# A change to a kernel

A Trainium2 kernel in raw Bass. Each change is traced through the code before it is run; then its result is given, and at the end why.

## The inputs

From the reference program:

~~~python
kernel_name = 'mk_conv_attn_hybrid_d2_conv_nchw256_7611d1'
~~~

The reference program's inputs, by name, type and shape:

~~~text
x: float32 [4, 256, 64, 64]
L0_conv_w_off: float32 [18, 256, 3, 3]
L0_conv_b_off: float32 [18]
L0_conv_w_conv: float32 [256, 256, 3, 3]
L0_conv_gamma: float32 [256]
L0_conv_beta: float32 [256]
L1_attn_w_qkv: float32 [768, 256]
L1_attn_b_qkv: float32 [768]
L1_attn_rel_pos: float32 [8, 127]
L1_attn_w_out: float32 [256, 256]
L1_attn_b_out: float32 [256]
L1_ffn_router_w: float32 [8, 256]
L1_ffn_w1: float32 [8, 256, 256]
L1_ffn_b1: float32 [8, 256]
L1_ffn_w2: float32 [8, 256, 256]
L1_ffn_b2: float32 [8, 256]
~~~

## The kernel

This version passes the check below. Parts that the changes do not touch are left out, as marked.

~~~python
from contextlib import ExitStack
import concourse.bass as bass
from concourse import mybir
F32 = mybir.dt.float32
I32 = mybir.dt.int32
ALU = mybir.AluOpType
ACT = mybir.ActivationFunctionType
AX_X = mybir.AxisListType.X
P = 128
B, C, H, W = 4, 256, 64, 64
HALVES = C // P
N = H * W
TAPS = 9
OFFS = 2 * TAPS
OPAD = 32
PADW = W + 2
ENTRIES = PADW * PADW
CORNERS = 4
CHUNK = 512
IMG_CHUNKS = N // CHUNK
TILES = B * IMG_CHUNKS
PXT = CHUNK // P
# ... lines 23 to 27 left out
E = 8
# ... lines 29 to 31 left out
STEP_TILES = -(-(TOP_K * N + E * (P - 1)) // (P * IMG_CHUNKS))
EXPERT_TILES = STEP_TILES * IMG_CHUNKS
def upto(value, top):
    return value if isinstance(value, int) else value.with_bounds(min_val=0, max_val=top)
def at_least(eng, semaphore, value):
    if not isinstance(value, int) or value > 0:
        eng.wait_ge(semaphore, value)
# ... lines 39 to 48 left out
def sample_table_stage(nc, x, w_off, b_off, table, keep, const):
# ... lines 50 to 52 left out
    ROUNDS = 2
    STATS = N // CHUNK
    x_v = x.rearrange("b (h p) y x -> b p h (y x)", p=P)
    table_v = table.rearrange("(b y x) (s c) -> b y x s c", b=B, y=PADW, s=CORNERS)
    with ExitStack() as ctx:
# ... lines 58 to 64 left out
        padded = sb("padded", [P, HALVES, PADW, PADW])
        tok = sb("tok", [P, 2, GROUP_TILES, C])
        zero = sb("zero", [P, CORNERS * C])
        group = sb("group", [P, P])
        base = sb("base", [P, ROUNDS, PXT, 4, OFFS])
# ... lines 70 to 97 left out
        dve_gate, pool_gate, sp_gate = sem("dve_gate"), sem("pool_gate"), sem("sp_gate")
# ... lines 99 to 117 left out
        def images(eng, body):
            with eng.Fori(0, B // 2 - 1) as pair:
                body(pair, 0, 2)
                body(pair, 1, 2)
            body(B // 2 - 1, 0, 1)
            body(B // 2 - 1, 1, 0)
        @block.sync
        def _(sp):
            sp.dma_start(ident[:, :], const["ident_c"]).then_inc(const_in, 16)
            sp.dma_start(group[:, :], const["group_c"]).then_inc(const_in, 16)
            sp.dma_start(base[:, :, :, :, :].rearrange("p a b c d -> p (a b c d)"),
# ... lines 129 to 141 left out
            for y, s0, s1 in rows:
                for b in range(B):
                    sp.dma_start(tv[b, y, :, s0 * C:s1 * C],
                                 zero[0:PADW, 0:(s1 - s0) * C]).then_inc(border_out, 16)
            for dy in range(2):
                y0 = 1 - dy
                for xx, s0, s1 in ((PADW - 1, 2 * dy, 2 * dy + 2), (0, 2 * dy, 2 * dy + 1),
                                   (PADW - 2, 2 * dy + 1, 2 * dy + 2)):
                    for b in range(B):
                        sp.dma_start(tv[b, y0:y0 + H, xx, s0 * C:s1 * C],
                                     zero[0:H, 0:(s1 - s0) * C]).then_inc(border_out, 16)
            def write_image(pair, par, more):
                b = pair * 2 + par
                image = b if isinstance(b, int) else sp.snap(upto(b, B - 1))
                for g in range(GROUPS):
                    sp.wait_ge(tok_ready, b * (GROUPS * 4) + 4 * (g + 1))
                    sp.sem_inc(sp_gate, 1)
# ... lines 159 to 166 left out
                if more == 2:
                    sp.wait_ge(turned, b * 16 + 16)
                    sp.wait_ge(padded_ready, b * HALVES + HALVES)
                    sp.sem_inc(sp_gate, 1)
                    behind = b + 2 if isinstance(b, int) else sp.snap(upto(b + 2, B - 1))
# ... lines 172 to 174 left out
            for i in range(2):
                sp.wait_ge(table_out[i], 16 * 8 * 2 * B)
            sp.wait_ge(border_out, 16 * 9 * B)
            sp.wait_ge(boff_in, 64)
        @block.gpsimd
        def _(pool):
            pool.memset(boff[:, :], 0.0).then_inc(boff_zero, 1)
            pool.memset(power[:, :], -0.5).then_inc(set_up, 1)
            pool.memset(zero[:, :], 0.0).then_inc(set_up, 1)
            pool.memset(woff[:, :, :, OFFS:OPAD], 0.0).then_inc(set_up, 1)
            pool.memset(padded[:, :, :, :], 0.0).then_inc(set_up, 1)
# ... lines 186 to 189 left out
            def pad_image(pair, par, more):
                b = pair * 2 + par
                at_least(pool, off_ready, b * 2)
                for h in range(HALVES):
                    pool.wait_ge(normed, b * 2 + h + 1)
                    pool.sem_inc(pool_gate, 1)
                    pool.tensor_copy(padded[:, h, 1:H + 1, 1:W + 1],
# ... lines 197 to 202 left out
        def _(dve):
# ... lines 204 to 207 left out
            def normalize(pair, par):
# ... lines 209 to 216 left out
                dve.sem_inc(dve_gate, 1)
# ... lines 218 to 236 left out
            def place_samples(pair, par, more):
# ... lines 238 to 241 left out
                image = upto(b, B - 1)
# ... lines 243 to 246 left out
                for r in range(ROUNDS):
                    here = ps_pos[:, r, :].rearrange("p (q j o) -> p q j o", q=PXT, j=4)[:, :, :, 0:OFFS]
                    dve.wait_ge(off_turned, b * 2 + r + 1)
                    dve.tensor_tensor(pos[:, :, :, :], here, base[:, r, :, :, :], ALU.add).then_inc(pos_taken, 1)
# ... lines 251 to 281 left out
        def _(act):
            act.wait_ge(boff_in, 64)
            def copy_image(pair, par, more):
                b = pair * 2 + par
                for g in range(GROUPS):
                    at_least(act, table_out[g % 2], (b * 2 + g // 2) * 128)
# ... lines 288 to 298 left out
        def _(pe):
# ... lines 300 to 305 left out
            def image(pair, par, more):
# ... lines 307 to 322 left out
                for r in range(ROUNDS):
                    pe.wait_ge(off_kept, b * 2)
                    pe.wait_ge(padded_ready, b * 2 + 2)
                    for h in range(HALVES):
                        for t in range(TAPS):
                            ky, kx = t // 3, t % 3
                            for j in range(4):
                                y = 8 * (4 * r + j) + ky
                                last = pe.matmul(ps_off[OPAD * j:OPAD * (j + 1), r, :], woff[:, h, t, :],
                                                 padded[:, h, y:y + 8, kx:kx + W],
# ... lines 333 to 344 left out
def conv_stage(nc, w_conv, gamma, beta, table, conv, keep):
# ... lines 346 to 356 left out
    with ExitStack() as ctx:
# ... lines 358 to 378 left out
        sp_gate = sem("conv_sp_gate")
# ... lines 380 to 404 left out
        def _(sp):
# ... lines 406 to 412 left out
            with sp.Fori(0, TILES // 2) as k:
                for par in range(2):
                    at = sp.snap(k * (2 * CHUNK) + par * CHUNK)
                    sp.wait_ge(conv_kept, k * 2 + par + 1)
                    sp.sem_inc(sp_gate, 1)
                    sp.dma_start(conv_v[:, :, bass.ds(at, CHUNK)], conv_sb[:, par, :, :])\
# ... lines 419 to 422 left out
        def _(pool):
            pool.memset(power[:, :], -0.5).then_inc(bn_step, 1)
            def step(s, par, k):
                pool.wait_ge(idx_ready, s + 1)
                for g in range(GATHERS):
                    if not isinstance(s, int) or s * GATHERS + g >= RING:
                        pool.wait_ge(mixed, s * GATHERS + g - RING + 1)
                        pool.sem_inc(pool_gate, 1)
                    q, t = slot_of(g)
                    pool.indirect_dma_start(rows[:, g % RING, :], None, table,
                                            bass.IndirectOffsetOnAxis(idx[:, par, q * TAPS + t:q * TAPS + t + 1], 0))\
# ... lines 434 to 438 left out
        def _(act):
            def conv_copy(par, n):
                act.wait_ge(conv_ready, n + 1)
                if not isinstance(n, int) or n >= 2:
                    act.wait_ge(conv_out[par], (n // 2) * 16 if isinstance(n, int) else upto(n >> 1, TILES) * 16)
                act.activation(conv_sb[:, par, :, :].rearrange("p m n -> p (m n)"),
                               ps_conv[:, par, :, :].rearrange("p m n -> p (m n)"), ACT.Copy).then_inc(conv_kept, 1)
            def step(s, par, k):
                act.wait_ge(idx_ready, s + 1)
                def file(n):
                    act.wait_ge(turned, s * NPAIR + n + 1)
                    half, t = n // TAPS, n % TAPS
                    if n == 0 and (not isinstance(s, int) or s >= 2):
# ... lines 452 to 455 left out
                for n in range(NPAIR):
                    for g in (2 * n, 2 * n + 1):
                        q, t = slot_of(g)
                        act.wait_ge(rows_in[g % RING], (s * (GATHERS // RING) + g // RING + 1) * 16)
                        if not isinstance(s, int) or s * NPAIR + n >= MIX:
# ... lines 461 to 466 left out
                    if n == 4 and (not isinstance(s, int) or s >= 2):
# ... lines 468 to 474 left out
        def _(dve):
# ... lines 476 to 484 left out
            def step(s, par, k):
                for n in range(NPAIR):
# ... lines 487 to 504 left out
                    if n == 2:
                        load_indices(upto((s + 1) & (TILES - 1), TILES - 1) if not isinstance(s, int) else s + 1,
                                     1 - par)
                    if n == 6 and (not isinstance(s, int) or s >= 2):
                        count(s - 2, par, s - 2 if isinstance(s, int) else upto(s - 2, TILES - 1))
# ... lines 510 to 526 left out
        def _(pe):
            pe.wait_ge(weights_in, 16 * (TAPS + 2))
            def product(s, par, kc):
                t, h = kc // HALVES, kc % HALVES
                pe.wait_ge(filed, s * NPAIR + TAPS + t + 1)
                if kc == 0 and (not isinstance(s, int) or s >= 2):
# ... lines 533 to 538 left out
            def step(s, par, k):
                for n in range(NPAIR):
                    pe.wait_ge(mixed, s * GATHERS + 2 * n + 2)
                    if not isinstance(s, int) or s * NPAIR + n >= MIX:
# ... lines 543 to 551 left out
                    if not isinstance(s, int) or s >= 1:
# ... lines 553 to 556 left out
def token_stage(nc, x, conv, d, out, keep):
    ident, bn_scale, bn_shift = keep["ident"], keep["bn_scale"], keep["bn_shift"]
    SUBS = CHUNK // P
    STEPS = TILES
    T_STEP, T_IMG = STEP_TILES, EXPERT_TILES
    T_ALL = T_IMG * B
    RING = 3
    assert T_STEP % RING == 0
    HID_LAG, OUT_LAG, STORE_LAG = 1, 2, 4
    SCATTER = 16 * TOP_K * SUBS
    REGION = N + P
    BUFFER = E * REGION
    x_v = x.rearrange("b (h p) y x -> b p h (y x)", p=P)
    conv_v = conv.rearrange("(h p) (b n) -> b p h n", p=P, b=B)
# ... lines 571 to 573 left out
    slots = nc.dram_tensor("slots", (2 * BUFFER, C), F32, kind="Internal").ap()
    results = [nc.dram_tensor(f"results{i}", (T_IMG * P, C), F32, kind="Internal").ap() for i in range(2)]
    base = nc.dram_tensor("firsts", (STEPS, P, SUBS * C), F32, kind="Internal").ap()
    with ExitStack() as ctx:
# ... lines 578 to 603 left out
        zero = sb("c_zero", [P, C])
# ... lines 605 to 637 left out
        place = sb("place", [P, SUBS, E])
# ... lines 639 to 643 left out
        row_hist = sb("row_hist", [P, STEPS, TOP_K * SUBS])
        gate_hist = sb("gate_hist", [P, STEPS, TOP_K * SUBS])
        pad_f = sb("pad_f", [P, E])
        pad_idx = sb("pad_idx", [P, E], I32)
# ... lines 648 to 655 left out
        ids = sb("ids", [1, OUT_LAG + T_ALL + T_STEP + E])
        packing = sb("packing", [1, 2, IMG_CHUNKS + 1, E])
        words_f = sb("words_f", [1, 2, IMG_CHUNKS + 1])
        words = sb("words", [1, 2, STEPS + 1], I32)
        row_in = sb("row_in", [1, T_ALL], I32)
        w1_of = sb("w1_of", [1, T_ALL], I32)
# ... lines 662 to 670 left out
        acc = sb("acc", [P, SUBS, C])
# ... lines 672 to 677 left out
        py = ps("py", [P, CHUNK])
# ... lines 679 to 729 left out
        padded = sem("padded")
        pads_out = sem("pads_out")
        table_order = sem("table_order")
        table_ready = sem("table_ready")
# ... lines 734 to 744 left out
        acc_in = sem("acc_in")
        acc_half = sem("acc_half")
        acc_done = sem("acc_done")
        out_turned = sem("out_turned")
        out_kept = sem("out_kept")
        stored = sem("stored")
        sp_gate, dve_gate, pool_gate = sem("c_sp_gate"), sem("c_dve_gate"), sem("c_pool_gate")
        pe_gate, act_gate = sem("c_pe_gate"), sem("c_act_gate")
# ... lines 753 to 755 left out
        def steps(eng, step, flush=None):
            for img in range(B + 2):
                i0 = img * IMG_CHUNKS
                if img == B + 1 and flush is not None:
                    flush()
                step(i0, 0, img)
                with eng.Fori(0, IMG_CHUNKS // 2 - 1) as k:
                    step(k * 2 + (i0 + 1), 1, img)
                    step(k * 2 + (i0 + 2), 0, img)
                step(i0 + IMG_CHUNKS - 1, 1, img)
        def has_front(i):
            return not isinstance(i, int) or i + 1 < STEPS
        def has_input(i):
            return not isinstance(i, int) or i + 2 < STEPS
        def has_routes(i, att):
            return not (isinstance(i, int) and i == 0) if att else isinstance(i, int) and i == STEPS
        def starts_image(i):
            return isinstance(i, int) and i % IMG_CHUNKS == 0
        def expert_of(eng, m):
            at = m if isinstance(m, int) else upto(m, STEPS)
            loaded = {}
            def who(t, lag):
                w, j = divmod(t - lag + OUT_LAG, E)
                if w not in loaded:
                    at_ap = words[0:1, w, at:at + 1] if isinstance(at, int) else words[0:1, w, bass.ds(at, 1)]
                    loaded[w] = eng.value_load(at_ap, min_val=0, max_val=8 ** E - 1)
                return upto((loaded[w] >> (3 * j)) & (E - 1), E - 1)
            return who
        def stages(img):
            return img < B, 1 <= img <= B, img >= 2
        def columns(eng, i):
            if isinstance(i, int):
                return i % IMG_CHUNKS * CHUNK + SHIFT, (i + 1) % IMG_CHUNKS * CHUNK
            return (eng.snap(upto((i & (IMG_CHUNKS - 1)) * CHUNK + SHIFT, N - BODY)),
# ... lines 790 to 800 stand in the diff
                body, rest = columns(sp, nxt)
                image = nxt // IMG_CHUNKS if isinstance(nxt, int) else sp.snap(upto(nxt >> 3, B - 1))
                at_least(sp, x_turned, turned)
                sp.sem_inc(sp_gate, 1)
                for src, dst in ((x_v, xl), (conv_v, yl)):
                    sp.dma_start(dst[:, par, :, 0:BODY], src[image, :, :, bass.ds(body, BODY)])\
                      .then_inc(loads_in[par], 16)
                    sp.dma_start(dst[:, par, :, BODY:CHUNK], src[image, :, :, bass.ds(rest, REST)])\
                      .then_inc(loads_in[par], 16)
            load(0, 0, 0)
# ... lines 811 to 818 left out
            sp.dma_start(rel.rearrange("p (h k) -> p h k", k=WIN),
                         bass.AP(d["rel_rev"].tensor, 0, [[1, WIN], [2 * WIN - 1, HEADS], [1, WIN]]))\
# ... lines 821 to 831 left out
            load(1, 1, 0)
            for h in range(HALVES):
                rows = slice(h * P, (h + 1) * P)
                sp.dma_start(w2[:, h, :, :], d["w_2"][:, rows, :].rearrange("e p n -> p e n")).then_inc(experts_in, 16)
            sp.dma_start(b1[:, :, :].rearrange("p e h -> p (e h)"), d["b_1"])\
              .then_inc(experts_in, 16)
# ... lines 838 to 845 stand in the diff
                    e = sp.value_load(w1_of[0:1, entry], min_val=0, max_val=E - 1)
                    at_least(sp, hid_ready, g - RING + 1)
# ... lines 848 to 854 stand in the diff
                    else:
                        image = img - 1
                        row = sp.snap(upto((g - image * T_IMG) * P, (T_IMG - 1) * P))
                    sp.wait_ge(y_kept, g + 1)
                    sp.sem_inc(sp_gate, 1)
                    r = (t - STORE_LAG) % RING
                    sp.dma_start(results[image % 2][bass.ds(row, P), :], ys[:, r, :]).then_inc(ys_out[r], 16)
# ... lines 862 to 883 stand in the diff
                    sp.sem_inc(sp_gate, 1)
                    sp.dma_start(base[which, :, :], first[:, :]).then_inc(first_out, 16)
                if com:
                    body, rest = columns(sp, c)
                    sp.wait_ge(out_kept, (c + 1) * 2)
                    sp.sem_inc(sp_gate, 1)
                    sp.dma_start(out_v[img - 2, :, :, bass.ds(body, BODY)], final[:, :, 0:BODY]).then_inc(stored, 16)
# ... lines 891 to 897 stand in the diff
                sp.wait_ge(loads_in[par], 64 * (STEPS // 2 + 1))
            sp.wait_ge(first_out, 16 * STEPS)
            for r in range(RING):
                sp.wait_ge(ys_out[r], 16 * (T_ALL // RING))
        @block.gpsimd
        def _(pool):
# ... lines 904 to 907 left out
            pool.memset(zero[:, :], 0.0).then_inc(tables, 1)
# ... lines 909 to 917 left out
            def scatter(i, par):
                pool.wait_ge(placed, i + 1)
                pool.sem_inc(pool_gate, 1)
                for u in range(SUBS):
                    for k in range(TOP_K):
                        pool.indirect_dma_start(
                            slots, bass.IndirectOffsetOnAxis(scat_idx[:, par, k, u:u + 1], 0),
                            tok[:, par, u, :], None).then_inc(scattered[par], 16)
# ... lines 926 to 941 left out
            add_x(1, 1)
            add_bo(0, 0)
            inverse_root(0, 1)
# ... lines 945 to 958 stand in the diff
                    add_x(i + 2, par)
                if com:
                    if isinstance(c, int) and c % IMG_CHUNKS == 0:
                        all_results(img - 1)
                    pool.wait_ge(cidx_ready, c + 1)
                    pool.sem_inc(pool_gate, 1)
                    for u in range(SUBS):
                        for k in range(TOP_K):
# ... lines 967 to 972 stand in the diff
                    at_least(pool, first_out, i * 16)
                    pool.tensor_tensor(first[:, :], res[:, par, :, :].rearrange("p u c -> p (u c)"),
                                       tok[:, par, :, :].rearrange("p u c -> p (u c)"), ALU.add)\
# ... lines 976 to 982 stand in the diff
                pool.wait_ge(scattered[par], SCATTER * (STEPS // 2))
            pool.wait_ge(pads_out, 16 * E * B)
        @block.scalar
        def _(act):
# ... lines 987 to 991 left out
            def relu(i, par):
                act.wait_ge(loads_in[par], (half_of(i) + 1) * 64)
                for h in range(HALVES):
# ... lines 995 to 1008 stand in the diff
                    e = who(t, HID_LAG)
                    for f in range(HALVES):
                        last = act.activation(hid_t[:, (par + t + 1) % 2, f, :], ph[:, f * P:(f + 1) * P], ACT.Gelu,
                                              bias=b1[:, e, f:f + 1])
                    last.then_inc(hid_kept, 1)
            def keep_x(j):
                act.wait_ge(x_turned, j + 1)
                at_least(act, bo_added, j)
# ... lines 1017 to 1020 left out
            def keep_q(j):
                act.wait_ge(q_ready, j + 1)
                at_least(act, scored, j * SUBS)
# ... lines 1024 to 1046 left out
            keep_q(0)
            keep_k(0)
            keep_x(1)
            def step(i, par, img):
# ... lines 1051 to 1056 stand in the diff
                    exp_scores(i, 0)
                if has_routes(i, att):
                    exp_logits(i - 1)
                if front:
# ... lines 1061 to 1075 stand in the diff
                if front:
                    keep_k(i + 1)
                slot(1)
                if att:
                    keep_probs(i, 0)
                slot(2)
                if att:
                    keep_probs(i, 1)
                slot(3)
                slot(4)
# ... lines 1086 to 1088 left out
                slot(5)
                slot(6)
                if com:
                    for v in range(2):
                        act.wait_ge(out_turned, c * 2 + v + 1)
                        at_least(act, stored, c * 32)
# ... lines 1095 to 1097 left out
                if att and has_input(i):
                    keep_x(i + 2)
                slot(7)
                if att:
                    act.wait_ge(n2_turned, i + 1)
                    act.activation(tok_t[:, :, :].rearrange("p h n -> p (h n)"), ga_all, ACT.Copy).then_inc(n2_kept, 1)
                slot(8)
# ... lines 1105 to 1111 stand in the diff
            dve.wait_ge(weights_in, 16 * WEIGHTS)
            dve.wait_ge(tables, TABLES)
# ... lines 1114 to 1121 stand in the diff
                    at_least(dve, ys_out[r], (m * (T_STEP // RING) + (t - OUT_LAG) // RING) * 16)
                    dve.tensor_tensor(ys[:, r, :], py[:, 0:C], b2[:, who(t, OUT_LAG), :], ALU.add)\
                       .then_inc(y_kept, 1)
            def places(i, par, img):
                def chained(ins):
                    ins.then_inc(place_order, 1)
                    dve.wait_ge(place_order, porder.next(i))
                def over_u(a):
                    return a.unsqueeze(1).broadcast_to([P, SUBS, E])
                def over_e(a):
                    return a[:, :].unsqueeze(2).broadcast_to([P, SUBS, E])
                porder.begin()
                dve.wait_ge(ranked, i + 1)
                before_ = pf[:, 0:SUBS * E].rearrange("p (u e) -> p u e", e=E)
                chained(dve.tensor_tensor(place[:, :, :], before_, over_u(filled[:, :]), ALU.add))
                dve.tensor_tensor(filled[:, :], filled[:, :], pf[:, 64:64 + E], ALU.add)
                chained(dve.tensor_tensor(place[:, :, :], place[:, :, :], over_u(region[:, img % 2, :]), ALU.add))
                chained(dve.tensor_tensor(place[:, :, :], place[:, :, :], sel[:, :, :], ALU.mult))
                dve.tensor_reduce(high[:, :], place[:, :, :], AX_X, ALU.max)
                chained(dve.tensor_reduce(both[:, :], place[:, :, :], AX_X, ALU.add))
                dve.tensor_tensor(is_high[:, :, :], place[:, :, :], over_e(high), ALU.is_equal)
                chained(dve.tensor_tensor(both[:, :], both[:, :], high[:, :], ALU.subtract))
                chained(dve.tensor_tensor(sel[:, :, :], sel[:, :, :], is_high[:, :, :], ALU.subtract))
                hist = i if isinstance(i, int) else upto(i, STEPS - 1)
                dve.tensor_tensor(weighed[:, :, :], is_high[:, :, :], comb[:, :, :], ALU.mult)
                chained(dve.tensor_tensor(comb[:, :, :], sel[:, :, :], comb[:, :, :], ALU.mult))
                dve.tensor_reduce(gate_hist[:, hist, 0:SUBS], weighed[:, :, :], AX_X, ALU.add)
                dve.tensor_reduce(gate_hist[:, hist, SUBS:2 * SUBS], comb[:, :, :], AX_X, ALU.add)
                at_least(dve, scattered[par], half_of(i) * SCATTER)
                for k, rows in enumerate((high, both)):
                    dve.tensor_copy(row_hist[:, hist, k * SUBS:(k + 1) * SUBS], rows[:, :])
                    last = dve.tensor_scalar(scat_idx[:, par, k, :], rows[:, :], -1.0, None, ALU.add)
                last.then_inc(placed, 1)
                porder.end()
            def tile_table(img):
# ... lines 1157 to 1162 left out
                at_least(dve, pads_out, 16 * E * img)
                dve.tensor_tensor(pad_f[:, :], filled[:, :], row_id[:, :], ALU.add)
                chained(dve.tensor_scalar(gap[:, :], filled[:, :], float(P - 1), None, ALU.add))
                dve.tensor_scalar(pad_idx[:, :], pad_f[:, :], first_row, None, ALU.add).then_inc(padded, 1)
# ... lines 1167 to 1184 left out
                own = ids[:, OUT_LAG + img * T_IMG:OUT_LAG + (img + 1) * T_IMG]
# ... lines 1186 to 1196 left out
                for w in range(2):
                    for j in range(IMG_CHUNKS + 1):
# ... lines 1199 to 1202 left out
                n = img * IMG_CHUNKS
                dve.tensor_copy(words[:, :, n:n + IMG_CHUNKS + 1], words_f[:, :, :]).then_inc(table_ready, 1)
# ... lines 1205 to 1211 left out
            def norm_stats(nth, j, rows, ordered):
# ... lines 1213 to 1215 left out
                dve.sem_inc(dve_gate, 1)
# ... lines 1217 to 1262 left out
            def shift(i, v):
                last_step = isinstance(i, int) and i % IMG_CHUNKS == IMG_CHUNKS - 1
# ... lines 1265 to 1294 left out
            def route(i):
                dve.wait_ge(route_exp, i + 1)
                routed_on(i, dve.tensor_reduce(rsum[:, :], rexp[:, :, :], AX_X, ALU.add))
                routed_on(i, dve.reciprocal(rsum[:, :], rsum[:, :]))
                routed_on(i, dve.tensor_tensor(rprob[:, :, :], rexp[:, :, :], over_e(rsum), ALU.mult))
                mine = rprob[:, :, :].unsqueeze(3).broadcast_to([P, SUBS, E, E])
                other = rprob[:, :, :].unsqueeze(2).broadcast_to([P, SUBS, E, E])
                before_ = lower[:, :].rearrange("p (e f) -> p e f", f=E).unsqueeze(1).broadcast_to([P, SUBS, E, E])
                routed_on(i, dve.tensor_tensor(same[:, :, :, :], other, mine, ALU.is_equal))
                dve.tensor_tensor(more[:, :, :, :], other, mine, ALU.is_gt)
                routed_on(i, dve.tensor_tensor(same[:, :, :, :], same[:, :, :, :], before_, ALU.mult))
                routed_on(i, dve.tensor_tensor(more[:, :, :, :], more[:, :, :, :], same[:, :, :, :], ALU.add))
                routed_on(i, dve.tensor_reduce(rank[:, :, :], more[:, :, :, :], AX_X, ALU.add))
                routed_on(i, dve.tensor_scalar(sel[:, :, :], rank[:, :, :], 1.5, None, ALU.is_lt))
                routed_on(i, dve.tensor_tensor(chosen[:, :, :], sel[:, :, :], rprob[:, :, :], ALU.mult))
                routed_on(i, dve.tensor_reduce(rsum[:, :], chosen[:, :, :], AX_X, ALU.add))
                routed_on(i, dve.tensor_scalar(rsum[:, :], rsum[:, :], 1e-12, None, ALU.max))
                routed_on(i, dve.reciprocal(rsum[:, :], rsum[:, :]))
                dve.tensor_tensor(comb[:, :, :], chosen[:, :, :], over_e(rsum), ALU.mult).then_inc(comb_ready, 1)
                rorder.end()
            def step(i, par, img):
# ... lines 1316 to 1331 stand in the diff
                if com:
                    which = c if isinstance(c, int) else upto(c, STEPS - 1)
                    dve.tensor_copy(cgate[:, par, :], gate_hist[:, which, :])
                    mine = (P, TOP_K * SUBS, E)
                    ins = dve.tensor_tensor(region_of[:, :, :], row_hist[:, which, :].unsqueeze(2).broadcast_to(mine),
# ... lines 1337 to 1340 left out
                                      shrink[:, img % 2, :].unsqueeze(1).broadcast_to(mine), ALU.mult)\
                       .then_inc(cidx_order, 1)
                    dve.wait_ge(cidx_order, 3 * c + 2)
                    dve.tensor_reduce(shift_by[:, :], region_of[:, :, :], AX_X, ALU.add).then_inc(cidx_order, 1)
# ... lines 1345 to 1359 stand in the diff
                if front:
# ... lines 1361 to 1368 stand in the diff
                    dve.wait_ge(acc_in, (c + 1) * 16)
                    for u in range(SUBS):
                        dve.wait_ge(got_in[u], (c + 1) * 32)
                        dve.scalar_tensor_tensor(acc[:, u, :], got[:, 0, u, :], cgate[:, par, u:u + 1], acc[:, u, :],
                                                 ALU.mult, ALU.add).then_inc(acc_half, 1)
                    for u in range(SUBS):
                        dve.wait_ge(acc_half, c * SUBS + u + 1)
                        dve.scalar_tensor_tensor(acc[:, u, :], got[:, 1, u, :], cgate[:, par, SUBS + u:SUBS + u + 1],
                                                 acc[:, u, :], ALU.mult, ALU.add).then_inc(acc_done, 1)
                slot(5)
# ... lines 1379 to 1382 left out
                slot(6)
                if att:
                    at_least(dve, scattered[par], half_of(i) * SCATTER)
                    normalize(1, i, res[:, par, :, :], lambda u: tok[:, par, u, :], n2_ready)
                    border.end()
                slot(7)
                if att and has_input(i):
                    first_stats(i + 2)
                if routes and not new_image:
                    places(i - 1, 1 - par, img)
                slot(8)
                if att and has_input(i):
                    first_norm(i + 2)
# ... lines 1396 to 1402 stand in the diff
            pe.wait_ge(weights_in, 16 * WEIGHTS)
            pe.matmul(ga[:, 0, :], flip, rel, start=True, stop=True).then_inc(bias_turned, 1)
            pe.wait_ge(tables, TABLES)
# ... lines 1406 to 1420 stand in the diff
                    r = (t - HID_LAG) % RING
                    for f in range(HALVES):
                        for h in range(HALVES):
# ... lines 1424 to 1430 stand in the diff
                    e = who(t, OUT_LAG)
                    for f in range(HALVES):
                        last = pe.matmul(py[:, 0:C], hid_t[:, (par + t) % 2, f, :], w2[:, f, e, :],
                                         start=(f == 0), stop=(f == HALVES - 1))
                    last.then_inc(y_ready, 1)
            def turn_x(j, par):
                pe.wait_ge(summed, j + 1)
                at_least(pe, v_kept, j)
# ... lines 1439 to 1486 left out
            def count_before(i):
                pe.wait_ge(comb_ready, i + 1)
                chosen_by = sel[:, :, :].rearrange("p u e -> p (u e)")
                pe.matmul(pf[:, 0:SUBS * E], strict[:, :], chosen_by, start=True, stop=False)
                for u in range(1, SUBS):
                    pe.matmul(pf[:, u * E:SUBS * E], ones[:, :], chosen_by[:, 0:(SUBS - u) * E],
                              start=False, stop=(u == SUBS - 1))
                for u in range(SUBS):
                    last = pe.matmul(pf[:, 64:64 + E], ones[:, :], sel[:, u, :], start=(u == 0), stop=(u == SUBS - 1))
                last.then_inc(ranked, 1)
# ... lines 1497 to 1500 left out
            make_v(0)
            turn_x(1, 1)
            def step(i, par, img):
# ... lines 1504 to 1509 stand in the diff
                    at_least(pe, n2_kept, i)
                    score(i, 0)
                if front:
                    turn_normed(i + 1)
                    make_q(i + 1)
                if att:
# ... lines 1516 to 1532 stand in the diff
                slot(1)
                if att:
                    pe.wait_ge(shifted, 2 * i + 2)
                    turn_probs(i, 0)
                slot(2)
# ... lines 1538 to 1543 stand in the diff
                    pe.wait_ge(p_kept, (i + 1) * SUBS)
                    pe.wait_ge(v_kept, i + 1)
                    for w in range(WINS):
                        for g in range(PAIRS):
# ... lines 1548 to 1554 left out
                slot(5)
# ... lines 1556 to 1563 left out
                slot(6)
                if com:
                    for v in range(2):
                        pe.wait_ge(acc_done, c * SUBS + 2 * v + 2)
                        at_least(pe, out_kept, c * 2 + v)
                        if routes:
                            pe.wait_ge(placed if new_image else route_in, i)
                        for h in range(HALVES):
                            for u in (2 * v, 2 * v + 1):
                                at = h * 256 + (u % 2) * P
                                last = turn(pf[:, at:at + P], acc[:, u, h * P:(h + 1) * P])
                        last.then_inc(out_turned, 1)
                if att and has_input(i):
                    turn_x(i + 2, par)
                slot(7)
                if routes and not new_image:
                    if com:
                        pe.wait_ge(out_kept, (c + 1) * 2)
                    count_before(i - 1)
# ... lines 1583 to 1588 left out
                slot(8)
                if att:
                    pe.wait_ge(n2_kept, i + 1)
                    if com:
                        pe.wait_ge(out_kept, (c + 1) * 2)
                    if routes:
                        pe.wait_ge(placed, i)
                    for u in range(SUBS):
                        for h in range(HALVES):
                            last = pe.matmul(pf[:, 128 + u * E:128 + (u + 1) * E], tok_t[:, h, u * P:(u + 1) * P],
                                             wr[:, h, :], start=(h == 0), stop=(h == HALVES - 1))
                    last.then_inc(routed, 1)
# ... lines 1601 to 1607 stand in the diff
        "ident": ctx.enter_context(nc.sbuf_tensor("ident", [P, P], F32)),
        "bn_scale": ctx.enter_context(nc.sbuf_tensor("bn_scale", [P, HALVES], F32)),
        "bn_shift": ctx.enter_context(nc.sbuf_tensor("bn_shift", [P, HALVES], F32)),
    }
def gather_buffers(nc, ctx):
    return {
        "idx_all": ctx.enter_context(nc.sbuf_tensor("idx_all", [P, B, 2, 4, PXT, TAPS], I32)),
        "wts_all": ctx.enter_context(nc.sbuf_tensor("wts_all", [P, B, 2, 4, PXT, TAPS, CORNERS], F32)),
    }
def constants():
# ... lines 1618 to 1621 left out
    base = np.zeros((P, 2, PXT, 4, TAPS, 2), np.float32)
    base[..., 0] = 2 * (16 * r + 4 * j + q) + p // W + t // 3 - 1
    base[..., 1] = p % W + t % 3 - 1 + 0 * (r + q + j)
# ... lines 1625 to 1632 left out
    return {
# ... lines 1634 to 1641 left out
        "base_c": base.reshape(P, -1),
# ... lines 1643 to 1646 left out
def build(nc, d, out):
    with ExitStack() as ctx:
        table = nc.dram_tensor("table", (B * ENTRIES, CORNERS * C), F32, kind="Internal").ap()
        conv = nc.dram_tensor("conv_raw", (C, B * N), F32, kind="Internal").ap()
# ... lines 1651 to 1684 left out
def kernel(**inputs):
# ... lines 1686 to 1691 left out
    out = nc.dram_tensor("out", (B, C, H, W), F32, kind="ExternalOutput").ap()
# ... lines 1693 to 1695 left out
~~~

## The check

Each version is built for the chip and then run in the instruction-level simulator with its race detector on. The run must end, and the outputs must be finite and agree with the reference within bounds. A version can fail by a data race, a semaphore race, a deadlock, NaN or inf, wrong values, a read of memory that it has not written, or a refusal by the build. The simulator fills memory that was never written with NaN and refuses most reads of bytes that still belong to an earlier tile.

## Change 1, to the kernel above

~~~diff
--- before.py
+++ after.py
@@ -790,11 +790,15 @@
                     eng.snap(upto(((i + 1) & (IMG_CHUNKS - 1)) * CHUNK, N - REST)))
         def half_of(i):
             return i // 2 if isinstance(i, int) else upto(i >> 1, STEPS)
-        def tile(m, t, lag):
+        def tile(m, t, lag, old=False):
             g = m * T_STEP + t - lag
-            if isinstance(m, int) and not 0 <= g < T_ALL:
+            if isinstance(m, int) and (not 0 <= g < T_ALL or m % IMG_CHUNKS == 0 and old != (t < lag)):
                 return None
             return g
+        def due(t, i):
+            if not starts_image(i):
+                return (t,)
+            return {6: (0, 1, 2, 3), 7: (4, 5), 8: (6, 7, 8)}.get(t, ())
         @block.sync
         def _(sp):
             def load(nxt, par, turned):
@@ -838,8 +842,8 @@
             sp.dma_start(b2[:, :, :].rearrange("p e n -> p (e n)"), d["b_2"].partition_broadcast(P))\
               .then_inc(experts_in, 16)
             load(2, 0, 1)
-            def expert_slot(m, t, img):
-                g = tile(m, t, 0)
+            def expert_slot(m, t, img, old=False):
+                g = tile(m, t, 0, old)
                 if g is not None:
                     entry = slice(g, g + 1) if isinstance(g, int) else bass.ds(upto(g, T_ALL - 1), 1)
                     row = sp.value_load(row_in[0:1, entry], min_val=0, max_val=2 * BUFFER - P)
@@ -848,7 +852,7 @@
                     sp.sem_inc(sp_gate, 1)
                     sp.dma_start(xs[:, t % RING, :], slots[bass.ds(row, P), :]).then_inc(xs_in[t % RING], 16)
                     sp.dma_start(w1[:, t % RING, :, :], w1_v[e, :, :, :]).then_inc(xs_in[t % RING], 16)
-                g = tile(m, t, STORE_LAG)
+                g = tile(m, t, STORE_LAG, old)
                 if g is not None:
                     if isinstance(g, int):
                         image, row = g // T_IMG, g % T_IMG * P
@@ -862,22 +866,25 @@
             def step(i, par, img):
                 att, exp, com = stages(img)
                 m, c = i - IMG_CHUNKS, i - 2 * IMG_CHUNKS
+                if exp and starts_image(i):
+                    for t in range(STORE_LAG):
+                        expert_slot(m, t, img, old=True)
+                if att and has_input(i):
+                    load((i + 3) & (STEPS - 1), 1 - par, i + 2)
+                if com:
+                    which = c if isinstance(c, int) else sp.snap(upto(c, STEPS - 1))
+                    at_least(sp, out_turned, c * 2)
+                    sp.sem_inc(sp_gate, 1)
+                    sp.dma_start(acc[:, :, :].rearrange("p u c -> p (u c)"), base[which, :, :]).then_inc(acc_in, 16)
                 if exp and isinstance(m, int) and m % IMG_CHUNKS == 0:
                     sp.wait_ge(table_ready, img)
                     for half in range(2):
                         sp.wait_ge(scattered[half], SCATTER * (IMG_CHUNKS // 2) * img)
                     sp.wait_ge(pads_out, 16 * E * img)
                     sp.sem_inc(sp_gate, 1)
-                if com:
-                    which = c if isinstance(c, int) else sp.snap(upto(c, STEPS - 1))
-                    at_least(sp, out_turned, c * 2)
-                    sp.sem_inc(sp_gate, 1)
-                    sp.dma_start(acc[:, :, :].rearrange("p u c -> p (u c)"), base[which, :, :]).then_inc(acc_in, 16)
                 for t in range(T_STEP):
                     if exp:
                         expert_slot(m, t, img)
-                    if t == 1 and att and has_input(i):
-                        load((i + 3) & (STEPS - 1), 1 - par, i + 2)
                 if att:
                     which = i if isinstance(i, int) else sp.snap(upto(i, STEPS - 1))
                     sp.wait_ge(first_ready, i + 1)
@@ -891,7 +898,7 @@
                     sp.dma_start(out_v[img - 2, :, :, bass.ds(rest, REST)], final[:, :, BODY:CHUNK]).then_inc(stored, 16)
             def flush():
                 for t in range(STORE_LAG):
-                    expert_slot(STEPS, t, B + 1)
+                    expert_slot(STEPS, t, B + 1, old=True)
             steps(sp, step, flush)
             sp.wait_ge(stored, 32 * STEPS)
             for par in range(2):
@@ -945,14 +952,6 @@
             def step(i, par, img):
                 att, exp, com = stages(img)
                 c = i - 2 * IMG_CHUNKS
-                new_image = isinstance(i, int) and i % IMG_CHUNKS == 0
-                if new_image and exp:
-                    scatter(i - 1, 1 - par)
-                if exp and isinstance(i, int) and i % IMG_CHUNKS == 0:
-                    pool.wait_ge(padded, img)
-                    for e in range(E):
-                        pool.indirect_dma_start(slots, bass.IndirectOffsetOnAxis(pad_idx[:, e:e + 1], 0),
-                                                zero[:, :], None).then_inc(pads_out, 16)
                 if att and has_front(i):
                     add_bo(i + 1, 1 - par)
                 if att and has_input(i):
@@ -967,6 +966,13 @@
                             pool.indirect_dma_start(got[:, k, u, :], None, results[img % 2],
                                                     bass.IndirectOffsetOnAxis(cidx[:, par, k * SUBS + u:k * SUBS + u + 1], 0))\
                                 .then_inc(got_in[u], 16)
+                if starts_image(i) and exp:
+                    scatter(i - 1, 1 - par)
+                if exp and isinstance(i, int) and i % IMG_CHUNKS == 0:
+                    pool.wait_ge(padded, img)
+                    for e in range(E):
+                        pool.indirect_dma_start(slots, bass.IndirectOffsetOnAxis(pad_idx[:, e:e + 1], 0),
+                                                zero[:, :], None).then_inc(pads_out, 16)
                 if att:
                     inverse_root(1, i)
                     pool.wait_ge(n2_ready, i + 1)
@@ -976,7 +982,7 @@
                         .then_inc(first_ready, 1)
                     if has_input(i):
                         inverse_root(0, i + 2)
-                    if not new_image:
+                    if not starts_image(i):
                         scatter(i - 1, 1 - par)
             steps(pool, step)
             for par in range(2):
@@ -995,14 +1001,14 @@
                     last = act.activation(yl[:, par, h, :], yl[:, par, h, :], ACT.Relu,
                                           bias=bn_shift[:, h:h + 1], scale=bn_scale[:, h:h + 1])
                 last.then_inc(relued, 1)
-            def expert_slot(m, t, par, who):
-                g = tile(m, t, 0)
+            def expert_slot(m, t, par, who, old=False):
+                g = tile(m, t, 0, old)
                 if g is not None:
                     act.wait_ge(xs_turned, g + 1)
                     at_least(act, hid_ready, g - 1)
                     act.activation(xs_t[:, (par + t) % 2, :, :].rearrange("p h n -> p (h n)"), pt[:, 0:C],
                                    ACT.Copy).then_inc(xs_kept, 1)
-                g = tile(m, t, HID_LAG)
+                g = tile(m, t, HID_LAG, old)
                 if g is not None:
                     act.wait_ge(hid_ready, g + 1)
                     at_least(act, y_ready, g - 1)
@@ -1051,6 +1057,21 @@
                 att, exp, com = stages(img)
                 front = att and has_front(i)
                 m, c = i - IMG_CHUNKS, i - 2 * IMG_CHUNKS
+                who = expert_of(act, m) if exp else None
+                if exp and starts_image(i):
+                    for t in range(OUT_LAG):
+                        expert_slot(m, t, par, who, old=True)
+                    who = None
+                def slot(place):
+                    nonlocal who
+                    if not exp:
+                        return
+                    for t in due(place, i):
+                        if who is None:
+                            act.wait_ge(table_ready, img)
+                            act.sem_inc(act_gate, 1)
+                            who = expert_of(act, m)
+                        expert_slot(m, t, par, who)
                 if front:
                     keep_normed(i + 1)
                 if att:
@@ -1061,15 +1082,6 @@
                     keep_q(i + 1)
                 if att and has_input(i):
                     relu(i + 2, par)
-                who = None
-                if exp:
-                    if isinstance(m, int) and m % IMG_CHUNKS == 0:
-                        act.wait_ge(table_ready, img)
-                        act.sem_inc(act_gate, 1)
-                    who = expert_of(act, m)
-                def slot(t):
-                    if exp:
-                        expert_slot(m, t, par, who)
                 slot(0)
                 if att:
                     exp_scores(i, 1)
@@ -1105,7 +1117,7 @@
             def flush():
                 who = expert_of(act, STEPS)
                 for t in range(OUT_LAG):
-                    expert_slot(STEPS, t, 0, who)
+                    expert_slot(STEPS, t, 0, who, old=True)
             steps(act, step, flush)
         @block.vector
         def _(dve):
@@ -1114,8 +1126,8 @@
             dve.wait_ge(experts_in, 16 * EXPERTS)
             forder, border = Tally(FRONT_K), Tally(BACK_K)
             rorder, porder, torder = Tally(ROUTE_K), Tally(PLACE_K), Tally(TABLE_K)
-            def expert_slot(m, t, par, who):
-                g = tile(m, t, OUT_LAG)
+            def expert_slot(m, t, par, who, old=False):
+                g = tile(m, t, OUT_LAG, old)
                 if g is not None:
                     dve.wait_ge(y_ready, g + 1)
                     r = (t - OUT_LAG) % RING
@@ -1316,16 +1328,27 @@
                 att, exp, com = stages(img)
                 front = att and has_front(i)
                 m, c = i - IMG_CHUNKS, i - 2 * IMG_CHUNKS
+                who = expert_of(dve, m) if exp else None
+                if exp and starts_image(i):
+                    for t in range(OUT_LAG):
+                        expert_slot(m, t, par, who, old=True)
+                    who = None
+                def slot(place):
+                    nonlocal who
+                    if not exp:
+                        return
+                    for t in due(place, i):
+                        if who is None:
+                            dve.wait_ge(table_ready, img)
+                            dve.sem_inc(dve_gate, 1)
+                            who = expert_of(dve, m)
+                        expert_slot(m, t, par, who)
                 if att:
                     border.begin()
                     shift(i, 0)
                 routes, new_image = has_routes(i, att), starts_image(i)
                 if routes:
                     take_logits(i - 1)
-                if routes and new_image:
-                    route(i - 1)
-                    places(i - 1, 1 - par, img - 1)
-                    tile_table(img - 1)
                 if att:
                     divide(i, 0)
                     shift(i, 1)
@@ -1345,15 +1368,6 @@
                     dve.wait_ge(cidx_order, 3 * c + 3)
                     dve.tensor_tensor(cidx[:, par, :], row_hist[:, which, :], shift_by[:, :], ALU.subtract)\
                        .then_inc(cidx_ready, 1)
-                who = None
-                if exp:
-                    if isinstance(m, int) and m % IMG_CHUNKS == 0:
-                        dve.wait_ge(table_ready, img)
-                        dve.sem_inc(dve_gate, 1)
-                    who = expert_of(dve, m)
-                def slot(t):
-                    if exp:
-                        expert_slot(m, t, par, who)
                 slot(0)
                 if att:
                     divide(i, 1)
@@ -1361,8 +1375,11 @@
                     keep_k(i + 1)
                 slot(1)
                 slot(2)
-                if routes and not new_image:
+                if routes:
                     route(i - 1)
+                if routes and new_image:
+                    places(i - 1, 1 - par, img - 1)
+                    tile_table(img - 1)
                 slot(3)
                 slot(4)
                 if com:
@@ -1396,7 +1413,7 @@
             def flush():
                 who = expert_of(dve, STEPS)
                 for t in range(OUT_LAG):
-                    expert_slot(STEPS, t, 0, who)
+                    expert_slot(STEPS, t, 0, who, old=True)
             steps(dve, step, flush)
         @block.tensor
         def _(pe):
@@ -1406,15 +1423,15 @@
             pe.wait_ge(experts_in, 16 * EXPERTS)
             def turn(dst, src):
                 return pe.matmul(dst, src, ident[:, :], is_transpose=True, start=True, stop=True)
-            def expert_slot(m, t, par, who):
-                g = tile(m, t, 0)
+            def expert_slot(m, t, par, who, old=False):
+                g = tile(m, t, 0, old)
                 if g is not None:
                     pe.wait_ge(xs_in[t % RING], (m * (T_STEP // RING) + t // RING + 1) * 32)
                     at_least(pe, xs_kept, g)
                     for h in range(HALVES):
                         last = turn(pt[:, h * P:(h + 1) * P], xs[:, t % RING, h * P:(h + 1) * P])
                     last.then_inc(xs_turned, 1)
-                g = tile(m, t, HID_LAG)
+                g = tile(m, t, HID_LAG, old)
                 if g is not None:
                     pe.wait_ge(xs_kept, g + 1)
                     at_least(pe, hid_kept, g)
@@ -1424,7 +1441,7 @@
                             last = pe.matmul(ph[:, f * P:(f + 1) * P], w1[:, r, h, f * P:(f + 1) * P],
                                              xs_t[:, (par + t + 1) % 2, h, :], start=(h == 0), stop=(h == HALVES - 1))
                     last.then_inc(hid_ready, 1)
-                g = tile(m, t, OUT_LAG)
+                g = tile(m, t, OUT_LAG, old)
                 if g is not None:
                     pe.wait_ge(hid_kept, g + 1)
                     at_least(pe, y_kept, g)
@@ -1504,6 +1521,21 @@
                 att, exp, com = stages(img)
                 front = att and has_front(i)
                 m, c = i - IMG_CHUNKS, i - 2 * IMG_CHUNKS
+                who = expert_of(pe, m) if exp else None
+                if exp and starts_image(i):
+                    for t in range(OUT_LAG):
+                        expert_slot(m, t, par, who, old=True)
+                    who = None
+                def slot(place):
+                    nonlocal who
+                    if not exp:
+                        return
+                    for t in due(place, i):
+                        if who is None:
+                            pe.wait_ge(table_ready, img)
+                            pe.sem_inc(pe_gate, 1)
+                            who = expert_of(pe, m)
+                        expert_slot(m, t, par, who)
                 if att:
                     pe.wait_ge(k_kept_act, i + 1)
                     pe.wait_ge(k_kept_dve, i + 1)
@@ -1516,17 +1548,6 @@
                     pe.wait_ge(shifted, 2 * i + 1)
                     score(i, 1)
                 routes, new_image = has_routes(i, att), starts_image(i)
-                if routes and new_image:
-                    count_before(i - 1)
-                who = None
-                if exp:
-                    if isinstance(m, int) and m % IMG_CHUNKS == 0:
-                        pe.wait_ge(table_ready, img)
-                        pe.sem_inc(pe_gate, 1)
-                    who = expert_of(pe, m)
-                def slot(t):
-                    if exp:
-                        expert_slot(m, t, par, who)
                 slot(0)
                 if front:
                     make_k(i + 1)
@@ -1538,6 +1559,8 @@
                 if att:
                     pe.wait_ge(p_kept, i * SUBS + 2)
                     turn_probs(i, 1)
+                if routes and new_image:
+                    count_before(i - 1)
                 slot(3)
                 slot(4)
                 if att:
@@ -1601,7 +1624,7 @@
             def flush():
                 who = expert_of(pe, STEPS)
                 for t in range(OUT_LAG):
-                    expert_slot(STEPS, t, 0, who)
+                    expert_slot(STEPS, t, 0, who, old=True)
             steps(pe, step, flush)
 def keep_buffers(nc, ctx):
     return {
~~~

### Trace

1. Hunks in order.
- `tile(..., old)` and `due`: which tile index a slot handles; `due` regroups the first step of an image as 6→(0..3), 7→(4,5), 8→(6,7,8).
- SP `expert_slot`: `old` is passed through; `xs`, `w1`, `ys`, `results`.
- SP `step`: old stores first, then `load`, then the `acc` load, then the table gate, then the tiles.
- SP flush: `old=True`.
- Pool: at an image's start, `scatter(i-1)` and the pad scatter move behind the gathers; `new_image` becomes `starts_image(i)`.
- ACT, DVE, PE `expert_slot`, `slot` and flush: old tiles first, table gate inside `slot`; `words`, `table_ready`, gates.
- DVE: `route`, `places`, `tile_table` of a new image move behind slot 2.
- PE: `count_before(i - 1)` of a new image moves behind `turn_probs(i, 1)`; bank of `pf`.

2. Coverage of tiles. T_STEP = ceil((8192+1016)/1024) = 9, T_IMG = 72, T_ALL = 288.
- m=0, old: g = t-lag < 0, so None. m=0, new: t>=lag gives g=0...
- m=8, old: lag 1 gives 71; lag 2 gives 70, 71; lag 4 gives 68..71; lag 0 never. m=8, new: lag 1 starts at t=1 with 72, lag 2 at t=2, lag 4 at t=4.
- m=7 (int) and symbolic m: every t, as before.
- Flush m=32: `m % IMG_CHUNKS == 0`, so `old=True` is needed and is given; lag 2 gives 286, 287, lag 4 gives 284..287.
Every tile occurs once per stage. `due` covers 0..8 once.

3. Do the old tiles read a valid expert word before the new table exists? At i=16, `who(0, OUT_LAG)` is w=0, j=0 in column 8. `tile_table(0)` wrote `words[:, :, n:n + IMG_CHUNKS + 1]`, columns 0..8, so column 8 holds the ids of tiles 70 and 71 in its first two fields. Each engine passed `table_ready` >= 1 in step 8. The later fields belong to tiles 72 on and are not used: largest old index is j=1. After the old tiles `who = None` drops the cached word, and `expert_of` is made again after `table_ready, img`. The flush reads column 32, written by `tile_table(3)`.

4. `tile_table(1)` rewrites column 8. Can that overtake the loads of ACT or PE?
- ACT loads it for g=71, then `hid_kept` reaches 72.
- PE loads it for g=70; for g=71 it waits `hid_kept` 72, then `y_ready` reaches 72.
- DVE's old t=1 waits `y_ready` 72, and `tile_table` comes later on DVE.
Both loads precede the write by semaphores. SP's reads of `row_in` and `w1_of` for g=71 precede its DMA, which PE waited for through `xs_in`.

5. Do the old tiles at i=16 progress?
- PE t=0: g=71 hidden needs `xs_kept` 72, from ACT's step 15 slot 8. g=70 out needs `hid_kept` 71, same place.
- ACT t=0: needs `hid_ready` 72 from PE t=0. PE t=1 then has `hid_kept` 72.
- DVE t=0: r=1, `ys_out[1]` >= (24-1)*16 = 368; slot 1's 23rd store is tile 67, stored at SP step 15, t=8. DVE t=1: `ys_out[2]` >= 368 is tile 68, SP's first old store, which needs `y_kept` 69 only.
SP stands before no table wait here, so no cycle.

6. SP's moved loads. `load((i + 3) & ..., 1 - par, i + 2)` overwrites the buffers of item i+1. Its wait `x_turned` i+2 means `turn_x(i+1)` is done, which followed `summed`. Did the expert slots 0 and 1 order anything more? In image 0 there are no such slots, so the explicit wait carries it there. The `acc` load keeps `out_turned` c*2. `base[c]` was written 16 steps earlier; for c up to 30, Pool's `first_out` wait and `first_ready` lead back to SP.

7. DVE's new place for routing, i=8. `take_logits(7)` stays early; ACT's `exp_logits(7)` is before its slot 0; `route(7)` now runs where it does in ordinary steps. PE reaches `count_before(7)` after `p_kept` 34 and waits `comb_ready` 8. DVE reaches `route` after `divide(8,1)` and `keep_k(9)`, which want `make_k(9)`, earlier on PE. Then `places` waits `ranked`, which PE gives. `tile_table(0)` has no pads wait; `tile_table(1)` wants `pads_out` 128, issued in step 8. No cycle.

8. Does `count_before` collide in the `pf` bank? The logits were read by `take_logits`, ahead of `comb_ready`. ACT's reads of the previous output turns were waited for in the previous step's slot 8: `out_kept, (c + 1) * 2`; step 31 has `att`, so i=32 is covered too. After it, the output turns wait `placed if new_image else route_in`, value i, and the logits matmul waits `placed, i`. `places(i-1)` raises `placed` to i after its reads of `pf`. PE's lines in slots 4 and 5 are left out; if they wrote `pf`, the old early `places` would no longer shield them. Nothing printed shows such a write, and an ordinary step keeps logits in `pf` only until `route_in`, a wait first met in slot 6.

9. Does the later `tile_table` disturb the combine of the same step? The combine reads `shrink[:, img % 2, :]`, image img-2's entry; `tile_table(img - 1)` is for the other parity. `row_hist` column c is from 15 steps ago. Its body is partly left out.

10. Pool, i=16: gathers first. `all_results(1)` needs the stores up to 71, the old stores of SP. `cidx_ready` comes from DVE ahead of slot 0. Then `scatter(15)` waits `placed` 16, then `padded` 2, both from DVE behind slot 2, where DVE waits for no later Pool work. DVE's `got_in` waits come afterwards and the gathers are already issued. `inverse_root(1, i)` follows, needed only by DVE's `normalize` after slot 6. `tok[:, 1-par]` is rewritten only after `scattered`. `slots` alternates between two buffers, and image 0's reads ended before `all_results`.

11. The grouped slots demand more than the former ones, so deadlock is tested anew, m=8 renumbered from 72.
- Slot 6: PE t=3 outputs 73 and needs `y_kept` 73, so DVE must be in its own slot 6. DVE gets there after `tile_table` and the combine; its lines between slots 5 and 6 are left out, but sit opposite PE's lines before PE's slot 6.
- SP in t=3 loads 75: `hid_ready` 73, PE's t=1 or 2. PE t=3 wants 75 in `xs_in`: given.
- Slot 7: PE t=5 outputs 75, needs tile 74 kept by DVE in slot 7, past `normalize(1, i)`. That wants Pool's `inverse_root`, which waits for no PE work beyond slot 6. DVE's 75 needs `ys` of 72 stored: SP t=4, with `hid_ready` 74 met by PE t=3 and `y_kept` 73.
- Slot 8: PE t=8 outputs 78 and needs 77 kept, DVE t=7 in slot 8. `first_stats(i+2)` before it rests on work of PE's slot 6 or earlier as far as printed.
- SP's t=8: `hid_ready` 78 from PE t=6, `y_kept` 77 from DVE t=6. Its `base` and `out_v` stores are wanted only in the next step.
No closed chain.

12. Buffers in the group: `xs_t[(par+t)%2]` rewritten for g only after `hid_ready` g-1; `hid_t` after `y_ready` g-1; `pt`, `ph`, `py` keep `xs_kept`, `hid_kept`, `y_kept`. These are per-tile counts, independent of the place.

13. Names and edges: `nonlocal who` binds to `step`'s `who`; Pool's last use of `new_image` is replaced. At i=32 `att` is false, `has_routes` is true, so `count_before(31)`, `route`, `places` and `scatter(31)` all run; at i=40 `exp` is false.

14. Weighing. No fault is found. The riskiest new access is the load of `words` column 8 ahead of the table wait; the `y_ready` wait of DVE's old slot orders its rewriting. Doubt remains in left-out lines of PE slots 4 and 5 and DVE slot 5. The forecast is a pass.

Verdict before the run: it passes the check (chance of passing: 83 in 100).

### Result

The version passed the check.

## Why change 1 passed

A near version deadlocked:

~~~text
DeadlockException: Deadlock detected!
simulate(): machine quiescent with 5 timeline(s) still parked — deadlock:
  Core 0: DVE waits for an instruction of its own.
  The program has branches, so an instruction said to be still to come may never run.
  Core 0: DVE is stuck at I-24668 (EventSemaphore, just before kernel.py:781): table_ready (Sem212) is 3 and must be >= 4. DVE I-24805 (TensorCopy, kernel.py:1216) would add 1, but comes 85 instructions after this wait, on the same engine.
[cut]
~~~

From that version to this one:

~~~diff
--- before.py
+++ after.py
@@ -797,5 +797,5 @@
             return g
         def due(t, i):
-            if not starts_image(i) or i >= STEPS:
+            if not starts_image(i):
                 return (t,)
             return {6: (0, 1, 2, 3), 7: (4, 5), 8: (6, 7, 8)}.get(t, ())
~~~

The weakest place is step 32, the last image start with expert work. There `img` is 4 and `att` is false, but `routes` and `new_image` are true, so DVE still has to run `tile_table(img - 1)` behind `slot(2)`. The first new tile on DVE meets `dve.wait_ge(table_ready, img)`. `due` gives no tile to places 0 to 5 at any image start (`if not starts_image(i)`, then `{6: (0, 1, 2, 3), ...}`), so this wait falls in slot 6, after the increment from `tile_table`.

The near version added `or i >= STEPS`. At step 32 `due(0, 32)` is then `(0,)`: slot 0 finds `who` None and waits for 4, while only the tables of images 0 to 2 exist. The message says exactly this: `table_ready` "is 3 and must be >= 4", and the TensorCopy that would add 1 comes 85 instructions later on the same engine. The deciding rule comes from the code and the message: one engine's stream cannot pass a wait whose only remaining increment stands behind it.

The old tiles need no new table. At steps 16, 24 and 32 they run first, read `words` column 8, 16 or 24, and are followed by `who = None`, which forces a fresh load after the wait. The last ones run in `flush` and read column 32.

On a chip. No chip run of this version is shown, and a pass in the simulator leaves that open.

The trace in hindsight. The forecast was right. Steps 3, 7 and 13 carry most of it: old words valid, routing free of a cycle, routing still run at 32. No step sets the `table_ready` wait against `tile_table` at step 32; only the grouping of `due` in step 1 and the slot 6 order in step 11 imply it.

Step 11 is false in two counts. "`hid_ready` 74 met by PE t=3": tile 73 is made at t=2 (72+2-1). "`hid_ready` 73, PE's t=1 or 2": it is t=1. Both true places are earlier, so the conclusion stands.

Steps 8, 9, 10 and 11 rest partly on left-out lines (PE slots 4 and 5, DVE slot 5, `tile_table`, `inverse_root`, `all_results`). The pass settles these doubts for the simulator only.

To carry over. When table-building is moved later in an engine's step, check for every image start, including the one past the last input step, that the first wait on that table comes after its increment on the same engine.
